# A change to a kernel

A Trainium2 kernel in raw Bass. Each change is traced through the code before it is run; then its result is given, and at the end why.

## The inputs

The reference program's inputs, by name, type and shape:

~~~text
r_dense_features: float32 [512, 128]
ids: int32 [512, 26]
tbl_0: float32 [1000, 128]
tbl_1: float32 [1000, 128]
tbl_2: float32 [125000, 128]
tbl_3: float32 [1000, 128]
tbl_4: float32 [12500, 128]
tbl_5: float32 [12500, 128]
tbl_6: float32 [1000, 128]
tbl_7: float32 [1250, 128]
tbl_8: float32 [1000, 128]
tbl_9: float32 [12500, 128]
tbl_10: float32 [12500, 128]
tbl_11: float32 [1000, 128]
tbl_12: float32 [1000, 128]
tbl_13: float32 [1250, 128]
tbl_14: float32 [1000, 128]
tbl_15: float32 [1000, 128]
tbl_16: float32 [1000, 128]
tbl_17: float32 [12500, 128]
tbl_18: float32 [1000, 128]
tbl_19: float32 [12500, 128]
tbl_20: float32 [1000, 128]
tbl_21: float32 [1250, 128]
tbl_22: float32 [1250, 128]
tbl_23: float32 [1250, 128]
tbl_24: float32 [12500, 128]
tbl_25: float32 [1250, 128]
W_top1: float32 [607, 512]
b_top1: float32 [512]
W_top2: float32 [512, 256]
b_top2: float32 [256]
W_top3: float32 [256, 1]
~~~

## The kernel

This version passes the check below.

~~~python
from contextlib import ExitStack
import numpy as np
import concourse.bass as bass
from concourse import mybir
P = 128
QUAD = 32
BATCH, DIM, SPARSE = 512, 128, 26
FEATS = SPARSE + 1
TILES = BATCH // P
SLOTS = P // 4
HID1, HID2 = 512, 256
N1, N2 = HID1 // P, HID2 // P
COLS = FEATS - 1
CHUNKS = -(-COLS // 4)
BANK = 512
SLOTS_PER_BANK = 16
GROUP = 4
ONEHOT_TABLES = (0, 1, 3, 6, 8)
ONEHOTS = len(ONEHOT_TABLES)
ROWS = 1000
RCHUNKS = 8
RPARTS = ROWS // RCHUNKS
DVE_CHUNKS = 6
DVE_STEP = 3
FIELD_AT = [0] + [1 + n for n in ONEHOT_TABLES] + [1 + n for n in range(SPARSE) if n not in ONEHOT_TABLES]
GATHERED = list(range(1 + ONEHOTS, FEATS))
GROUPS = [[g for g in range(4 * c + 1, 4 * c + 5) if g in GATHERED] for c in range(CHUNKS)]
GROUPS = [group for group in GROUPS if group]
LAST = TILES - 1
LAST_CUT = 5
STAGES = [(t, 0, CHUNKS) for t in range(LAST)] + [(LAST, 0, LAST_CUT), (LAST, LAST_CUT, CHUNKS)]
BESIDE = (3, 0, 0, 2)
AFTER_LOOKUP = [(), (0, 1), (2,), (3,), ()]
L1_AFTER, L3_AFTER = 1, 3
def last_position(c1):
    return min(4 * c1, COLS)
def copies(stage):
    _, c0, c1 = STAGES[stage]
    return 2 * min(4, last_position(c1) - 4 * c0)
def copies_done(stage):
    return sum(copies(u) for u in range(stage + 1))
def groups_of_stage(stage):
    t, c0, c1 = STAGES[stage]
    return [g for g, group in enumerate(GROUPS) if 4 * c0 < group[-1] <= last_position(c1)]
def chunk_rows(c):
    return QUAD * (min(4, COLS - 4 * c) - 1) + FEATS - 1
def tower(nc, dense, ids, oh_ids, tables, w_inter, w_dense, b1, w2, b2, w3, out):
    fp32, fp32r, i32 = mybir.dt.float32, mybir.dt.float32r, mybir.dt.int32
    ALU, ACT = mybir.AluOpType, mybir.ActivationFunctionType
    with ExitStack() as ctx:
        def sb(name, shape, dt=fp32):
            return ctx.enter_context(nc.sbuf_tensor(name, shape, dt))
        def pb(name, cols):
            return ctx.enter_context(nc.psum_tensor(name, [P, cols], fp32))
        def sem(name):
            return ctx.enter_context(nc.semaphore(name))
        ids_sb = sb("ids_sb", [P, TILES * SPARSE], i32)
        oh_ids_rows = sb("oh_ids_rows", [ONEHOTS, BATCH], i32)
        oh_ids_r = sb("oh_ids_r", [ONEHOTS, BATCH], fp32r)
        row_pick = sb("row_pick", [ONEHOTS, ONEHOTS, RPARTS], fp32r)
        oh_ids_sb = sb("oh_ids_sb", [RPARTS, ONEHOTS, BATCH], i32)
        rowno_i = sb("rowno_i", [RPARTS, RCHUNKS], i32)
        rowno = sb("rowno", [RPARTS, RCHUNKS])
        minus_rowno = sb("minus_rowno", [RPARTS, RCHUNKS])
        id_off = sb("id_off", [RPARTS, BATCH])
        table_sb = sb("table_sb", [RPARTS, 3, RCHUNKS * DIM])
        table_hi = sb("table_hi", [RPARTS, 2, RCHUNKS * DIM], fp32r)
        table_lo = sb("table_lo", [RPARTS, 2, RCHUNKS * DIM], fp32r)
        onehot = sb("onehot", [RPARTS, RCHUNKS, BATCH], fp32r)
        dense_sb = sb("dense_sb", [P, TILES, DIM])
        gathered = sb("gathered", [P, TILES, len(GATHERED), DIM])
        featT = sb("featT", [P, BATCH, FEATS])
        zT = sb("zT", [P, CHUNKS, BATCH])
        w_inter_sb = sb("w_inter_sb", [P, CHUNKS, HID1])
        w_dense_sb = sb("w_dense_sb", [P, 2, HID1])
        w_dsum = sb("w_dsum", [P, HID1])
        w2_sb = sb("w2_sb", [P, N1, HID2])
        w3_sb = sb("w3_sb", [P, N2])
        b1_sb = sb("b1_sb", [P, N1])
        b2_sb = sb("b2_sb", [P, N2])
        h1 = sb("h1", [P, N1, P])
        h2 = sb("h2", [P, N2, P])
        y_sb = sb("y_sb", [1, BATCH])
        ident = sb("ident", [P, P])
        fill_ps = [pb(f"fill_ps{i}", BANK) for i in range(2)]
        gram_ps = [pb(f"gram_ps{i}", 2 * BANK) for i in range(2)]
        h1_ps = pb("h1_ps", BANK)
        h2_ps = pb("h2_ps", BANK)
        ids_in = sem("ids_in")
        dense_in = sem("dense_in")
        table_in = [sem(f"table_in{k}") for k in range(ONEHOTS)]
        oh_ids_in = [sem(f"oh_ids_in{i}") for i in range(2)]
        oh_rows_in = sem("oh_rows_in")
        oh_rows_ready = sem("oh_rows_ready")
        row_pick_ready = sem("row_pick_ready")
        rowno_int = sem("rowno_int")
        minus_ready = sem("minus_ready")
        rowno_ready = sem("rowno_ready")
        hi_ready = sem("hi_ready")
        lo_ready = sem("lo_ready")
        ids_psum = sem("ids_psum")
        onehot_dve = sem("onehot_dve")
        onehot_act = sem("onehot_act")
        id_off_ready = sem("id_off_ready")
        onehot_used = sem("onehot_used")
        lookup_read = sem("lookup_read")
        w_inter_in = sem("w_inter_in")
        w_dense_in = sem("w_dense_in")
        w2_in = sem("w2_in")
        small_in = sem("small_in")
        rows_in = [[sem(f"rows_in{t}_{g}") for g in range(len(GROUPS))] for t in range(TILES)]
        ident_zero = sem("ident_zero")
        ident_ready = sem("ident_ready")
        zT_zeroed = sem("zT_zeroed")
        dsum_ready = sem("dsum_ready")
        filled = [sem(f"filled{i}") for i in range(2)]
        fill_read = [sem(f"fill_read{i}") for i in range(2)]
        gram_ready = sem("gram_ready")
        z_dve = sem("z_dve")
        z_act = sem("z_act")
        h1_psum = sem("h1_psum")
        h1_ready = sem("h1_ready")
        h1_act = sem("h1_act")
        h2_psum = sem("h2_psum")
        h2_ready = sem("h2_ready")
        y_psum = sem("y_psum")
        y_ready = sem("y_ready")
        out_done = sem("out_done")
        block = ctx.enter_context(nc.Block())
        def fill_no(t, g):
            return 1 + t * len(GROUPS) + g
        def dve_reads(t, g):
            return fill_no(t, g) % 2 == 0 and not transposed_early(t, g)
        def fills_of_bank(bank, upto):
            return (upto - bank + 1) // 2
        def transposed(n):
            return n // 2 + 1
        def lookup_ps(k):
            return gram_ps[k % 2][:, 0:BATCH]
        def group_source(bank, g):
            n = len(GROUPS[g])
            return fill_ps[bank][:, 0:n * P].rearrange("d (f b) -> d b f", f=n)
        def group_target(t, g):
            first = GROUPS[g][0]
            return featT[:, t * P:(t + 1) * P, first:first + len(GROUPS[g])]
        def z_source(stage, j, q):
            _, c0, c1 = STAGES[stage]
            rows = last_position(c1)
            view = gram_ps[stage % 2][QUAD * j:QUAD * j + rows, :].rearrange("i (k w) -> i k w", k=2)
            view = view[:, :, 0:SLOTS_PER_BANK * COLS].rearrange("i k (s g) -> i k s g", g=COLS)
            return view[:, :, :, 4 * c0 + q:rows:4].rearrange("i k s c -> i c k s")
        def z_target(stage, j, q):
            t, c0, c1 = STAGES[stage]
            rows = last_position(c1)
            c1 = c0 + len(range(4 * c0 + q, rows, 4))
            b0 = t * P + j * SLOTS
            return zT[QUAD * q:QUAD * q + rows, c0:c1, b0:b0 + SLOTS].rearrange("i c (k s) -> i c k s", k=2)
        def transposed_early(t, g):
            return t == 0 and any(g in groups for groups in AFTER_LOOKUP)
        def quadrants(stage):
            return range(copies(stage) // 2)
        def layer1_ps(t, n):
            if t == LAST and n >= N1 // 2:
                return gram_ps[len(STAGES) % 2][:, (n - N1 // 2) * P:(n - N1 // 2 + 1) * P]
            return h1_ps[:, n * P:(n + 1) * P]
        def oh_ids_ps(k):
            return (h1_ps, h2_ps)[k % 2][0:RPARTS, :]
        @block.sync
        def _(sp):
            def load_table(k):
                if k >= 3:
                    sp.wait_ge(hi_ready, k - 2)
                    sp.wait_ge(lo_ready, k - 2)
                rows = tables[ONEHOT_TABLES[k]].rearrange("(p c) d -> p (c d)", c=RCHUNKS)
                sp.dma_start(table_sb[:, k % 3, :], rows).then_inc(table_in[k], 16)
            sp.dma_start(ids_sb[:, :], ids).then_inc(ids_in, 16)
            load_table(0)
            sp.dma_start(oh_ids_sb[:, 0, :], oh_ids[0].partition_broadcast(RPARTS)).then_inc(oh_ids_in[0], 16)
            load_table(1)
            sp.dma_start(oh_ids_sb[:, 1:, :], oh_ids[1:].partition_broadcast(RPARTS)).then_inc(oh_ids_in[1], 16)
            sp.dma_start(dense_sb[:, :, :], dense.rearrange("(t p) d -> p t d", p=P)).then_inc(dense_in, 16)
            for k in range(2, ONEHOTS):
                load_table(k)
            sp.dma_start(w_dense_sb[:, :, :], w_dense).then_inc(w_dense_in, 16)
            sp.dma_start(w_inter_sb[:, :, :], w_inter).then_inc(w_inter_in, 16)
            sp.dma_start(w2_sb[:, :, :], w2.rearrange("(k p) n -> p k n", p=P)).then_inc(w2_in, 16)
            sp.dma_start(w3_sb[:, :], w3).then_inc(small_in, 16)
            sp.dma_start(b1_sb[:, :], b1).then_inc(small_in, 16)
            sp.dma_start(b2_sb[:, :], b2).then_inc(small_in, 16)
            sp.wait_ge(y_ready, TILES)
            sp.dma_start(out.rearrange("b a -> a b"), y_sb[:, :]).then_inc(out_done, 16)
            sp.wait_ge(out_done, 16)
        @block.gpsimd
        def _(pool):
            pool.memset(ident[:, :], 0.0).then_inc(ident_zero, 1)
            pool.iota(rowno_i[:, :], pattern=[[1, RCHUNKS]], base=0, channel_multiplier=RCHUNKS) \
                .then_inc(rowno_int, 1)
            pool.wait_ge(ident_zero, 1)
            pool.affine_select(out=ident[:, :], in_=ident[:, :], compare_op=ALU.not_equal, fill=1.0,
                               base=0, pattern=[[-1, P]], channel_multiplier=1).then_inc(ident_ready, 1)
            pool.wait_ge(ids_in, 16)
            for t in range(TILES):
                for g, group in enumerate(GROUPS):
                    for pos in group:
                        table = FIELD_AT[pos] - 1
                        col = t * SPARSE + table
                        pool.indirect_dma_start(
                            out=gathered[:, t, pos - GATHERED[0], :], out_offset=None, in_=tables[table],
                            in_offset=bass.IndirectOffsetOnAxis(ap=ids_sb[:, col:col + 1], axis=0),
                        ).then_inc(rows_in[t][g], 16)
        @block.scalar
        def _(act):
            act.dma_start(oh_ids_rows[:, :], oh_ids).then_inc(oh_rows_in, 16)
            def onehot_to_featT(k):
                act.wait_ge(onehot_used, RCHUNKS * (k + 1))
                nc.scalar.activation(featT[:, :, 1 + k], lookup_ps(k), ACT.Copy).then_inc(lookup_read, 1)
            def fill_to_featT(t, g):
                n = fill_no(t, g)
                if not dve_reads(t, g):
                    act.wait_ge(filled[n % 2], transposed(n))
                    nc.scalar.activation(group_target(t, g), group_source(n % 2, g), ACT.Copy) \
                        .then_inc(fill_read[n % 2], 1)
            def products_to_zT(stage):
                act.wait_ge(gram_ready, stage + 1)
                for j in (2, 3):
                    for q in quadrants(stage):
                        nc.scalar.activation(z_target(stage, j, q), z_source(stage, j, q), ACT.Copy) \
                            .then_inc(z_act, 1)
            def hidden1_last_half():
                act.wait_ge(h1_psum, LAST + 2)
                for n in range(N1 // 2, N1):
                    nc.scalar.activation(h1[:, n, :], layer1_ps(LAST, n), ACT.Relu, bias=b1_sb[:, n:n + 1]) \
                        .then_inc(h1_act, 1)
            def hidden2(t):
                act.wait_ge(h2_psum, t + 1)
                for n in range(N2):
                    nc.scalar.activation(h2[:, n, :], h2_ps[:, n * P:(n + 1) * P], ACT.Relu,
                                         bias=b2_sb[:, n:n + 1]).then_inc(h2_ready, 1)
            def high_parts(k):
                act.wait_ge(table_in[k], 16)
                if k >= 2:
                    act.wait_ge(onehot_used, RCHUNKS * (k - 1))
                nc.scalar.activation(table_hi[:, k % 2, :], table_sb[:, k % 3, :], ACT.Copy).then_inc(hi_ready, 1)
            act.wait_ge(rowno_int, 1)
            nc.scalar.activation(minus_rowno[:, :], rowno_i[:, :], ACT.Copy, scale=-1.0).then_inc(minus_ready, 1)
            act.wait_ge(oh_rows_in, 16)
            nc.scalar.activation(oh_ids_r[:, :], oh_ids_rows[:, :], ACT.Copy).then_inc(oh_rows_ready, 1)
            high_parts(0)
            act.wait_ge(minus_ready, 1)
            for k in range(ONEHOTS):
                act.wait_ge(oh_ids_in[min(k, 1)], 16)
                for c in range(DVE_CHUNKS, RCHUNKS):
                    done = k * (RCHUNKS - DVE_CHUNKS) + c - DVE_CHUNKS
                    if done:
                        act.wait_ge(onehot_act, done)
                    nc.scalar.activation(id_off[:, :], oh_ids_sb[:, k, :], ACT.Abs,
                                         bias=minus_rowno[:, c:c + 1]).then_inc(id_off_ready, 1)
                    if k > 0:
                        act.wait_ge(onehot_used, RCHUNKS * (k - 1) + c + 1)
                    act.wait_ge(id_off_ready, done + 1)
                    nc.scalar.activation(onehot[:, c, :], id_off[:, :], ACT.Relu, bias=1.0, scale=-1.0) \
                        .then_inc(onehot_act, 1)
                if k + 1 < ONEHOTS:
                    high_parts(k + 1)
                if k == 1:
                    act.wait_ge(filled[0], 1)
                    nc.scalar.activation(featT[:, :, 0], fill_ps[0][:, :], ACT.Copy).then_inc(fill_read[0], 1)
                if k >= 1:
                    onehot_to_featT(k - 1)
                    for g in AFTER_LOOKUP[k - 1]:
                        fill_to_featT(0, g)
            onehot_to_featT(ONEHOTS - 1)
            for g in AFTER_LOOKUP[ONEHOTS - 1]:
                fill_to_featT(0, g)
            act.wait_ge(small_in, 48)
            act.wait_ge(zT_zeroed, 2)
            for stage, (t, c0, c1) in enumerate(STAGES):
                for g in groups_of_stage(stage):
                    if not transposed_early(t, g):
                        fill_to_featT(t, g)
                products_to_zT(stage)
                if t > 0 and c0 == 0:
                    hidden2(t - 1)
            hidden1_last_half()
            hidden2(LAST)
        @block.vector
        def _(dve):
            def fill_to_featT(t, g):
                n = fill_no(t, g)
                if dve_reads(t, g):
                    dve.wait_ge(filled[0], transposed(n))
                    nc.vector.tensor_copy(group_target(t, g), group_source(0, g)).then_inc(fill_read[0], 1)
            def products_to_zT(stage):
                dve.wait_ge(gram_ready, stage + 1)
                for j in (0, 1):
                    for q in quadrants(stage):
                        nc.vector.tensor_copy(z_target(stage, j, q), z_source(stage, j, q)).then_inc(z_dve, 1)
            def hidden1(t):
                dve.wait_ge(h1_psum, t + 1)
                for n in range(N1 // 2 if t == LAST else N1):
                    nc.vector.tensor_scalar(h1[:, n, :], layer1_ps(t, n), b1_sb[:, n:n + 1], 0.0,
                                            ALU.add, ALU.max).then_inc(h1_ready, 1)
            def scores(t):
                dve.wait_ge(y_psum, t + 1)
                nc.vector.tensor_copy(y_sb[0:1, t * P:(t + 1) * P], h2_ps[0:1, N2 * P:(N2 + 1) * P]) \
                    .then_inc(y_ready, 1)
            nc.vector.memset(zT[:, :, 0:LAST * P], 0.0).then_inc(zT_zeroed, 1)
            dve.wait_ge(ident_ready, 1)
            of_pick = [ONEHOTS, ONEHOTS, RPARTS]
            nc.vector.tensor_copy(row_pick[:, :, :], ident[0:ONEHOTS, 0:ONEHOTS].unsqueeze(2).to_broadcast(of_pick)) \
                .then_inc(row_pick_ready, 1)
            dve.wait_ge(rowno_int, 1)
            nc.vector.tensor_copy(rowno[:, :], rowno_i[:, :]).then_inc(rowno_ready, 1)
            dve.wait_ge(rowno_ready, 1)
            for k in range(ONEHOTS):
                dve.wait_ge(ids_psum, k + 1)
                for c in range(0, DVE_CHUNKS, DVE_STEP):
                    if k > 0:
                        dve.wait_ge(onehot_used, RCHUNKS * (k - 1) + c + DVE_STEP)
                    of_step = [RPARTS, DVE_STEP, BATCH]
                    nc.vector.tensor_tensor(onehot[:, c:c + DVE_STEP, :],
                                            oh_ids_ps(k).unsqueeze(1).to_broadcast(of_step),
                                            rowno[:, c:c + DVE_STEP].unsqueeze(2).to_broadcast(of_step),
                                            ALU.is_equal).then_inc(onehot_dve, DVE_STEP)
                    if c == 0:
                        dve.wait_ge(hi_ready, k + 1)
                        nc.vector.tensor_tensor(table_lo[:, k % 2, :], table_sb[:, k % 3, :],
                                                table_hi[:, k % 2, :].bitcast(fp32), ALU.subtract) \
                            .then_inc(lo_ready, 1)
            nc.vector.memset(zT[:, :, LAST * P:], 0.0).then_inc(zT_zeroed, 1)
            dve.wait_ge(w_dense_in, 16)
            nc.vector.tensor_tensor(w_dsum[:, :], w_dense_sb[:, 0, :], w_dense_sb[:, 1, :], ALU.add) \
                .then_inc(dsum_ready, 1)
            dve.wait_ge(small_in, 48)
            dve.wait_ge(zT_zeroed, 2)
            for stage, (t, c0, c1) in enumerate(STAGES):
                for g in groups_of_stage(stage):
                    if not transposed_early(t, g):
                        fill_to_featT(t, g)
                    if t > 1 and g == L3_AFTER:
                        scores(t - 2)
                if t > 0 and c0 == 0:
                    hidden1(t - 1)
                products_to_zT(stage)
            scores(LAST - 1)
            hidden1(LAST)
            scores(LAST)
        @block.tensor
        def _(pe):
            def lookup(k):
                if k >= 2:
                    pe.wait_ge(lookup_read, k - 1)
                pe.wait_ge(lo_ready, k + 1)
                pe.wait_ge(hi_ready, k + 1)
                for c in range(RCHUNKS):
                    rows = slice(c * DIM, (c + 1) * DIM)
                    if c < DVE_CHUNKS:
                        pe.wait_ge(onehot_dve, DVE_CHUNKS * k + c + 1)
                    else:
                        pe.wait_ge(onehot_act, (RCHUNKS - DVE_CHUNKS) * k + c + 1 - DVE_CHUNKS)
                    nc.tensor.matmul(lookup_ps(k), table_hi[:, k % 2, rows], onehot[:, c, :],
                                     start=(c == 0), stop=False)
                    last = nc.tensor.matmul(lookup_ps(k), table_lo[:, k % 2, rows], onehot[:, c, :],
                                            start=False, stop=(c == RCHUNKS - 1))
                    last.then_inc(onehot_used, 1)
            def spread_ids(k):
                if k == 0:
                    pe.wait_ge(row_pick_ready, 1)
                    pe.wait_ge(oh_rows_ready, 1)
                if k >= 2:
                    pe.wait_ge(onehot_dve, DVE_CHUNKS * (k - 1))
                nc.tensor.matmul(oh_ids_ps(k), row_pick[:, k, :], oh_ids_r[:, :], start=True, stop=True) \
                    .then_inc(ids_psum, 1)
            def fill(t, g):
                n = fill_no(t, g)
                pe.wait_ge(rows_in[t][g], 16 * len(GROUPS[g]))
                if n >= 2:
                    pe.wait_ge(fill_read[n % 2], n // 2)
                for i, pos in enumerate(GROUPS[g]):
                    last = nc.tensor.transpose(fill_ps[n % 2][:, i * P:(i + 1) * P],
                                               gathered[:, t, pos - GATHERED[0], :], ident[:, :])
                last.then_inc(filled[n % 2], 1)
            def fills_in_featT(upto):
                for bank in range(2):
                    pe.wait_ge(fill_read[bank], fills_of_bank(bank, upto))
            def products_start(stage):
                t, c0, c1 = STAGES[stage]
                fills_in_featT(fill_no(t, groups_of_stage(stage)[-1]) + 1)
                if stage == 0:
                    pe.wait_ge(lookup_read, ONEHOTS)
                if stage >= 2:
                    pe.wait_ge(z_dve, copies_done(stage - 2))
                    pe.wait_ge(z_act, copies_done(stage - 2))
            def products(stage, part):
                t, c0, c1 = STAGES[stage]
                rows, first = last_position(c1), 4 * c0
                for s in range(part * SLOTS // N1, (part + 1) * SLOTS // N1):
                    col = BANK * (s // SLOTS_PER_BANK) + COLS * (s % SLOTS_PER_BANK)
                    for j in range(4):
                        b = t * P + j * SLOTS + s
                        last = nc.tensor.matmul(
                            gram_ps[stage % 2][QUAD * j:QUAD * j + rows, col + first:col + rows],
                            featT[:, b, 0:rows], featT[:, b, 1 + first:1 + rows], start=True, stop=True)
                if part == N1 - 1:
                    last.then_inc(gram_ready, 1)
            def layer1_start(stage):
                t, c0, c1 = STAGES[stage]
                if stage == 0:
                    pe.wait_ge(dsum_ready, 1)
                    pe.wait_ge(w_inter_in, 16)
                pe.wait_ge(z_dve, copies_done(stage))
                pe.wait_ge(z_act, copies_done(stage))
                if t > 0 and c0 == 0:
                    pe.wait_ge(h1_ready, N1 * t)
            def layer1(stage, n):
                t, c0, c1 = STAGES[stage]
                tile = slice(t * P, (t + 1) * P)
                units = slice(n * P, (n + 1) * P)
                if c0 == 0:
                    nc.tensor.matmul(layer1_ps(t, n), w_dsum[:, units], featT[:, tile, 0],
                                     start=(n == 0 or (t == LAST and n == N1 // 2)),
                                     stop=False, skip_group_check=True)
                for c in range(c0, c1):
                    k = chunk_rows(c)
                    last = nc.tensor.matmul(layer1_ps(t, n), w_inter_sb[0:k, c, units], zT[0:k, c, tile],
                                            start=False, stop=(c == CHUNKS - 1), skip_group_check=True)
                if c1 == CHUNKS and (n == N1 - 1 or (t == LAST and n == N1 // 2 - 1)):
                    last.then_inc(h1_psum, 1)
            def layer1_before(stage):
                layer1_start(stage)
                for n in range(N1 - BESIDE[stage]):
                    layer1(stage, n)
            def layer2(t):
                if t == 0:
                    pe.wait_ge(w2_in, 16)
                if t > 0:
                    pe.wait_ge(y_ready, t)
                for half in range(2):
                    if half == 0 or t < LAST:
                        pe.wait_ge(h1_ready, N1 * t + (half + 1) * N1 // 2)
                    else:
                        pe.wait_ge(h1_act, N1 // 2)
                    for n in range(N2):
                        for k in range(half * N1 // 2, (half + 1) * N1 // 2):
                            last = nc.tensor.matmul(h2_ps[:, n * P:(n + 1) * P], w2_sb[:, k, n * P:(n + 1) * P],
                                                    h1[:, k, :], start=(n == 0 and k == 0), stop=(k == N1 - 1),
                                                    skip_group_check=True)
                last.then_inc(h2_psum, 1)
            def layer3(t):
                if t == 0:
                    pe.wait_ge(small_in, 48)
                pe.wait_ge(h2_ready, N2 * (t + 1))
                for k in range(N2):
                    last = nc.tensor.matmul(h2_ps[0:1, N2 * P:(N2 + 1) * P], w3_sb[:, k:k + 1], h2[:, k, :],
                                            start=(k == 0), stop=(k == N2 - 1))
                last.then_inc(y_psum, 1)
            spread_ids(0)
            for k in range(ONEHOTS):
                if k + 1 < ONEHOTS:
                    spread_ids(k + 1)
                lookup(k)
                if k == 0:
                    pe.wait_ge(ident_ready, 1)
                    pe.wait_ge(dense_in, 16)
                    for t in range(TILES):
                        last = nc.tensor.transpose(fill_ps[0][:, t * P:(t + 1) * P], dense_sb[:, t, :], ident[:, :])
                    last.then_inc(filled[0], 1)
                for g in AFTER_LOOKUP[k]:
                    fill(0, g)
            for stage, (t, c0, c1) in enumerate(STAGES):
                for g in groups_of_stage(stage):
                    if not transposed_early(t, g):
                        fill(t, g)
                    if t > 0 and g == L1_AFTER:
                        layer1_before(stage - 1)
                    if t > 1 and g == L3_AFTER:
                        layer3(t - 2)
                if t == LAST and c0 > 0:
                    layer1_before(stage - 1)
                products_start(stage)
                for part in range(N1):
                    if stage > 0 and part >= N1 - BESIDE[stage - 1]:
                        layer1(stage - 1, part)
                    products(stage, part)
                if t > 0 and c0 == 0:
                    layer2(t - 1)
            layer3(LAST - 1)
            layer1_start(len(STAGES) - 1)
            for n in range(N1):
                layer1(len(STAGES) - 1, n)
            layer2(LAST)
            layer3(LAST)
def first_layer_layout(w1):
    w = np.zeros((P, CHUNKS, HID1), w1.dtype)
    for g in range(1, FEATS):
        c, q = divmod(g - 1, 4)
        for i in range(g):
            lo, hi = sorted((FIELD_AT[i], FIELD_AT[g]))
            pair = lo * FEATS - lo * (lo + 1) // 2 + (hi - lo - 1)
            w[QUAD * q + i, c] = w1[DIM + pair]
    return w
def kernel(**inputs):
    import numpy as _np
    import concourse.bacc as _bacc
    from concourse import mybir as _mybir
    from concourse.bass_utils import run_bass_kernel_spmd as _run
    arr = {k: _np.ascontiguousarray(v) for k, v in inputs.items()}
    w1 = arr["W_top1"]
    data = {
        "dense": arr["r_dense_features"],
        "ids": _np.ascontiguousarray(arr["ids"].reshape(TILES, P, SPARSE).transpose(1, 0, 2).reshape(P, -1)),
        **{f"tbl_{n}": arr[f"tbl_{n}"] for n in range(SPARSE)},
        "oh_ids": _np.ascontiguousarray(arr["ids"][:, list(ONEHOT_TABLES)].T),
        "w_inter": first_layer_layout(w1),
        "w_dense": _np.ascontiguousarray(_np.stack([w1[:DIM], w1[-DIM:]], axis=1)),
        "b1": _np.ascontiguousarray(arr["b_top1"].reshape(N1, P).T),
        "w2": arr["W_top2"],
        "b2": _np.ascontiguousarray(arr["b_top2"].reshape(N2, P).T),
        "w3": _np.ascontiguousarray(arr["W_top3"].reshape(N2, P).T),
    }
    nc = _bacc.Bacc("TRN2", target_bir_lowering=False, num_devices=1)
    ap = {k: nc.dram_tensor(k, v.shape, _mybir.dt.from_np(v.dtype), kind="ExternalInput").ap()
          for k, v in data.items()}
    out = nc.dram_tensor("scores", (BATCH, 1), _mybir.dt.float32, kind="ExternalOutput").ap()
    tower(nc, ap["dense"], ap["ids"], ap["oh_ids"], [ap[f"tbl_{n}"] for n in range(SPARSE)], ap["w_inter"], ap["w_dense"],
          ap["b1"], ap["w2"], ap["b2"], ap["w3"], out)
    r = _run(nc, [data], core_ids=[0])
    return r.results[0]["scores"]
~~~

## The check

Each version is built for the chip and then run in the instruction-level simulator with its race detector on. The run must end, and the outputs must be finite and agree with the reference within bounds. A version can fail by a data race, a semaphore race, a deadlock, NaN or inf, wrong values, a read of memory that it has not written, or a refusal by the build. The simulator fills memory that was never written with NaN and refuses most reads of bytes that still belong to an earlier tile.

## Change 1, to the kernel above

~~~diff
--- before.py
+++ after.py
@@ -15,11 +15,14 @@
 BANK = 512
 SLOTS_PER_BANK = 16
 GROUP = 4
-ONEHOT_TABLES = (0, 1, 3, 6, 8)
+ONEHOT_TABLES = (0, 1, 3, 6, 8, 11, 12, 14, 15, 16)
 ONEHOTS = len(ONEHOT_TABLES)
 ROWS = 1000
 RCHUNKS = 8
-RPARTS = ROWS // RCHUNKS
+PADDED = P * RCHUNKS
+RAW_BUFS = 3
+ROW_BUFS = 3
+SPLIT_BUFS = 3
 DVE_CHUNKS = 6
 DVE_STEP = 3
 FIELD_AT = [0] + [1 + n for n in ONEHOT_TABLES] + [1 + n for n in range(SPARSE) if n not in ONEHOT_TABLES]
@@ -30,7 +33,9 @@
 LAST_CUT = 5
 STAGES = [(t, 0, CHUNKS) for t in range(LAST)] + [(LAST, 0, LAST_CUT), (LAST, LAST_CUT, CHUNKS)]
 BESIDE = (3, 0, 0, 2)
-AFTER_LOOKUP = [(), (0, 1), (2,), (3,), ()]
+AFTER_LOOKUP = [[(0, 0), (0, 1)], [(0, 2)], [(0, 3), (0, 4)], [(1, 0)], [(1, 1)], [(1, 2)], [(1, 3), (1, 4)],
+                [(2, 0)], [(2, 1)], [(2, 2)]]
+EARLY = [fill for fills in AFTER_LOOKUP for fill in fills]
 L1_AFTER, L3_AFTER = 1, 3
 def last_position(c1):
     return min(4 * c1, COLS)
@@ -57,23 +62,22 @@
         ids_sb = sb("ids_sb", [P, TILES * SPARSE], i32)
         oh_ids_rows = sb("oh_ids_rows", [ONEHOTS, BATCH], i32)
         oh_ids_r = sb("oh_ids_r", [ONEHOTS, BATCH], fp32r)
-        row_pick = sb("row_pick", [ONEHOTS, ONEHOTS, RPARTS], fp32r)
-        oh_ids_sb = sb("oh_ids_sb", [RPARTS, ONEHOTS, BATCH], i32)
-        rowno_i = sb("rowno_i", [RPARTS, RCHUNKS], i32)
-        rowno = sb("rowno", [RPARTS, RCHUNKS])
-        minus_rowno = sb("minus_rowno", [RPARTS, RCHUNKS])
-        id_off = sb("id_off", [RPARTS, BATCH])
-        table_sb = sb("table_sb", [RPARTS, 3, RCHUNKS * DIM])
-        table_hi = sb("table_hi", [RPARTS, 2, RCHUNKS * DIM], fp32r)
-        table_lo = sb("table_lo", [RPARTS, 2, RCHUNKS * DIM], fp32r)
-        onehot = sb("onehot", [RPARTS, RCHUNKS, BATCH], fp32r)
+        row_pick = sb("row_pick", [ONEHOTS, ONEHOTS, P], fp32r)
+        rowno_i = sb("rowno_i", [P, RCHUNKS], i32)
+        rowno = sb("rowno", [P, RCHUNKS])
+        minus_rowno = sb("minus_rowno", [P, RCHUNKS])
+        id_off = sb("id_off", [P, RCHUNKS - DVE_CHUNKS, BATCH])
+        table_sb = sb("table_sb", [P, RAW_BUFS, RCHUNKS * DIM])
+        table_hi = sb("table_hi", [P, SPLIT_BUFS, RCHUNKS * DIM], fp32r)
+        table_lo = sb("table_lo", [P, SPLIT_BUFS, RCHUNKS * DIM], fp32r)
+        onehot = sb("onehot", [P, 2, RCHUNKS, BATCH], fp32r)
         dense_sb = sb("dense_sb", [P, TILES, DIM])
-        gathered = sb("gathered", [P, TILES, len(GATHERED), DIM])
+        gathered = sb("gathered", [P, ROW_BUFS, len(GATHERED), DIM])
         featT = sb("featT", [P, BATCH, FEATS])
+        denseT = sb("denseT", [P, BATCH])
         zT = sb("zT", [P, CHUNKS, BATCH])
         w_inter_sb = sb("w_inter_sb", [P, CHUNKS, HID1])
         w_dense_sb = sb("w_dense_sb", [P, 2, HID1])
-        w_dsum = sb("w_dsum", [P, HID1])
         w2_sb = sb("w2_sb", [P, N1, HID2])
         w3_sb = sb("w3_sb", [P, N2])
         b1_sb = sb("b1_sb", [P, N1])
@@ -89,7 +93,6 @@
         ids_in = sem("ids_in")
         dense_in = sem("dense_in")
         table_in = [sem(f"table_in{k}") for k in range(ONEHOTS)]
-        oh_ids_in = [sem(f"oh_ids_in{i}") for i in range(2)]
         oh_rows_in = sem("oh_rows_in")
         oh_rows_ready = sem("oh_rows_ready")
         row_pick_ready = sem("row_pick_ready")
@@ -98,7 +101,8 @@
         rowno_ready = sem("rowno_ready")
         hi_ready = sem("hi_ready")
         lo_ready = sem("lo_ready")
-        ids_psum = sem("ids_psum")
+        ids_for_dve = sem("ids_for_dve")
+        ids_for_act = sem("ids_for_act")
         onehot_dve = sem("onehot_dve")
         onehot_act = sem("onehot_act")
         id_off_ready = sem("id_off_ready")
@@ -113,6 +117,7 @@
         ident_ready = sem("ident_ready")
         zT_zeroed = sem("zT_zeroed")
         dsum_ready = sem("dsum_ready")
+        denseT_ready = sem("denseT_ready")
         filled = [sem(f"filled{i}") for i in range(2)]
         fill_read = [sem(f"fill_read{i}") for i in range(2)]
         gram_ready = sem("gram_ready")
@@ -130,13 +135,15 @@
         def fill_no(t, g):
             return 1 + t * len(GROUPS) + g
         def dve_reads(t, g):
-            return fill_no(t, g) % 2 == 0 and not transposed_early(t, g)
+            return fill_no(t, g) % 2 == 0
         def fills_of_bank(bank, upto):
             return (upto - bank + 1) // 2
         def transposed(n):
             return n // 2 + 1
         def lookup_ps(k):
-            return gram_ps[k % 2][:, 0:BATCH]
+            return gram_ps[k // 2 % 2][:, k % 2 * BANK:k % 2 * BANK + BATCH]
+        def lookup_pair(pair):
+            return gram_ps[pair % 2][:, :].rearrange("d (f b) -> d b f", f=2)
         def group_source(bank, g):
             n = len(GROUPS[g])
             return fill_ps[bank][:, 0:n * P].rearrange("d (f b) -> d b f", f=n)
@@ -156,37 +163,35 @@
             b0 = t * P + j * SLOTS
             return zT[QUAD * q:QUAD * q + rows, c0:c1, b0:b0 + SLOTS].rearrange("i c (k s) -> i c k s", k=2)
         def transposed_early(t, g):
-            return t == 0 and any(g in groups for groups in AFTER_LOOKUP)
+            return (t, g) in EARLY
         def quadrants(stage):
             return range(copies(stage) // 2)
         def layer1_ps(t, n):
             if t == LAST and n >= N1 // 2:
                 return gram_ps[len(STAGES) % 2][:, (n - N1 // 2) * P:(n - N1 // 2 + 1) * P]
             return h1_ps[:, n * P:(n + 1) * P]
-        def oh_ids_ps(k):
-            return (h1_ps, h2_ps)[k % 2][0:RPARTS, :]
         @block.sync
         def _(sp):
             def load_table(k):
-                if k >= 3:
-                    sp.wait_ge(hi_ready, k - 2)
-                    sp.wait_ge(lo_ready, k - 2)
+                if k >= RAW_BUFS:
+                    sp.wait_ge(hi_ready, k - RAW_BUFS + 1)
+                    sp.wait_ge(lo_ready, k - RAW_BUFS + 1)
                 rows = tables[ONEHOT_TABLES[k]].rearrange("(p c) d -> p (c d)", c=RCHUNKS)
-                sp.dma_start(table_sb[:, k % 3, :], rows).then_inc(table_in[k], 16)
+                sp.dma_start(table_sb[:, k % RAW_BUFS, :], rows).then_inc(table_in[k], 16)
             sp.dma_start(ids_sb[:, :], ids).then_inc(ids_in, 16)
             load_table(0)
-            sp.dma_start(oh_ids_sb[:, 0, :], oh_ids[0].partition_broadcast(RPARTS)).then_inc(oh_ids_in[0], 16)
             load_table(1)
-            sp.dma_start(oh_ids_sb[:, 1:, :], oh_ids[1:].partition_broadcast(RPARTS)).then_inc(oh_ids_in[1], 16)
             sp.dma_start(dense_sb[:, :, :], dense.rearrange("(t p) d -> p t d", p=P)).then_inc(dense_in, 16)
-            for k in range(2, ONEHOTS):
+            for k in range(2, 7):
                 load_table(k)
             sp.dma_start(w_dense_sb[:, :, :], w_dense).then_inc(w_dense_in, 16)
-            sp.dma_start(w_inter_sb[:, :, :], w_inter).then_inc(w_inter_in, 16)
-            sp.dma_start(w2_sb[:, :, :], w2.rearrange("(k p) n -> p k n", p=P)).then_inc(w2_in, 16)
             sp.dma_start(w3_sb[:, :], w3).then_inc(small_in, 16)
             sp.dma_start(b1_sb[:, :], b1).then_inc(small_in, 16)
             sp.dma_start(b2_sb[:, :], b2).then_inc(small_in, 16)
+            for k in range(7, ONEHOTS):
+                load_table(k)
+            sp.dma_start(w_inter_sb[:, :, :], w_inter).then_inc(w_inter_in, 16)
+            sp.dma_start(w2_sb[:, :, :], w2.rearrange("(k p) n -> p k n", p=P)).then_inc(w2_in, 16)
             sp.wait_ge(y_ready, TILES)
             sp.dma_start(out.rearrange("b a -> a b"), y_sb[:, :]).then_inc(out_done, 16)
             sp.wait_ge(out_done, 16)
@@ -200,20 +205,24 @@
                                base=0, pattern=[[-1, P]], channel_multiplier=1).then_inc(ident_ready, 1)
             pool.wait_ge(ids_in, 16)
             for t in range(TILES):
+                if t >= ROW_BUFS:
+                    for bank in range(2):
+                        pool.wait_ge(filled[bank], fills_of_bank(bank, fill_no(t - ROW_BUFS, len(GROUPS) - 1) + 1))
                 for g, group in enumerate(GROUPS):
                     for pos in group:
                         table = FIELD_AT[pos] - 1
                         col = t * SPARSE + table
                         pool.indirect_dma_start(
-                            out=gathered[:, t, pos - GATHERED[0], :], out_offset=None, in_=tables[table],
+                            out=gathered[:, t % ROW_BUFS, pos - GATHERED[0], :], out_offset=None, in_=tables[table],
                             in_offset=bass.IndirectOffsetOnAxis(ap=ids_sb[:, col:col + 1], axis=0),
                         ).then_inc(rows_in[t][g], 16)
         @block.scalar
         def _(act):
             act.dma_start(oh_ids_rows[:, :], oh_ids).then_inc(oh_rows_in, 16)
-            def onehot_to_featT(k):
-                act.wait_ge(onehot_used, RCHUNKS * (k + 1))
-                nc.scalar.activation(featT[:, :, 1 + k], lookup_ps(k), ACT.Copy).then_inc(lookup_read, 1)
+            def pair_to_featT(pair):
+                act.wait_ge(onehot_used, RCHUNKS * 2 * (pair + 1))
+                nc.scalar.activation(featT[:, :, 1 + 2 * pair:3 + 2 * pair], lookup_pair(pair), ACT.Copy) \
+                    .then_inc(lookup_read, 2)
             def fill_to_featT(t, g):
                 n = fill_no(t, g)
                 if not dve_reads(t, g):
@@ -238,9 +247,9 @@
                                          bias=b2_sb[:, n:n + 1]).then_inc(h2_ready, 1)
             def high_parts(k):
                 act.wait_ge(table_in[k], 16)
-                if k >= 2:
-                    act.wait_ge(onehot_used, RCHUNKS * (k - 1))
-                nc.scalar.activation(table_hi[:, k % 2, :], table_sb[:, k % 3, :], ACT.Copy).then_inc(hi_ready, 1)
+                if k >= SPLIT_BUFS:
+                    act.wait_ge(onehot_used, RCHUNKS * (k - SPLIT_BUFS + 1))
+                nc.scalar.activation(table_hi[:, k % SPLIT_BUFS, :], table_sb[:, k % RAW_BUFS, :], ACT.Copy).then_inc(hi_ready, 1)
             act.wait_ge(rowno_int, 1)
             nc.scalar.activation(minus_rowno[:, :], rowno_i[:, :], ACT.Copy, scale=-1.0).then_inc(minus_ready, 1)
             act.wait_ge(oh_rows_in, 16)
@@ -248,30 +257,31 @@
             high_parts(0)
             act.wait_ge(minus_ready, 1)
             for k in range(ONEHOTS):
-                act.wait_ge(oh_ids_in[min(k, 1)], 16)
+                act.wait_ge(ids_for_act, k + 1)
+                if k >= 1:
+                    act.wait_ge(onehot_act, (RCHUNKS - DVE_CHUNKS) * k)
                 for c in range(DVE_CHUNKS, RCHUNKS):
-                    done = k * (RCHUNKS - DVE_CHUNKS) + c - DVE_CHUNKS
-                    if done:
-                        act.wait_ge(onehot_act, done)
-                    nc.scalar.activation(id_off[:, :], oh_ids_sb[:, k, :], ACT.Abs,
+                    nc.scalar.activation(id_off[:, c - DVE_CHUNKS, :], h2_ps[:, :], ACT.Abs,
                                          bias=minus_rowno[:, c:c + 1]).then_inc(id_off_ready, 1)
-                    if k > 0:
-                        act.wait_ge(onehot_used, RCHUNKS * (k - 1) + c + 1)
-                    act.wait_ge(id_off_ready, done + 1)
-                    nc.scalar.activation(onehot[:, c, :], id_off[:, :], ACT.Relu, bias=1.0, scale=-1.0) \
-                        .then_inc(onehot_act, 1)
+                if k >= 2:
+                    act.wait_ge(onehot_used, RCHUNKS * (k - 1))
+                act.wait_ge(id_off_ready, (RCHUNKS - DVE_CHUNKS) * (k + 1))
+                nc.scalar.activation(onehot[:, k % 2, DVE_CHUNKS:, :], id_off[:, :, :], ACT.Relu, bias=1.0, scale=-1.0) \
+                    .then_inc(onehot_act, RCHUNKS - DVE_CHUNKS)
                 if k + 1 < ONEHOTS:
                     high_parts(k + 1)
                 if k == 1:
                     act.wait_ge(filled[0], 1)
+                    nc.scalar.activation(denseT[:, :], fill_ps[0][:, :], ACT.Copy).then_inc(denseT_ready, 1)
                     nc.scalar.activation(featT[:, :, 0], fill_ps[0][:, :], ACT.Copy).then_inc(fill_read[0], 1)
+                if k >= 2 and k % 2 == 0:
+                    pair_to_featT(k // 2 - 1)
                 if k >= 1:
-                    onehot_to_featT(k - 1)
-                    for g in AFTER_LOOKUP[k - 1]:
-                        fill_to_featT(0, g)
-            onehot_to_featT(ONEHOTS - 1)
-            for g in AFTER_LOOKUP[ONEHOTS - 1]:
-                fill_to_featT(0, g)
+                    for t, g in AFTER_LOOKUP[k - 1]:
+                        fill_to_featT(t, g)
+            for t, g in AFTER_LOOKUP[ONEHOTS - 1]:
+                fill_to_featT(t, g)
+            pair_to_featT(ONEHOTS // 2 - 1)
             act.wait_ge(small_in, 48)
             act.wait_ge(zT_zeroed, 2)
             for stage, (t, c0, c1) in enumerate(STAGES):
@@ -306,30 +316,33 @@
                     .then_inc(y_ready, 1)
             nc.vector.memset(zT[:, :, 0:LAST * P], 0.0).then_inc(zT_zeroed, 1)
             dve.wait_ge(ident_ready, 1)
-            of_pick = [ONEHOTS, ONEHOTS, RPARTS]
+            of_pick = [ONEHOTS, ONEHOTS, P]
             nc.vector.tensor_copy(row_pick[:, :, :], ident[0:ONEHOTS, 0:ONEHOTS].unsqueeze(2).to_broadcast(of_pick)) \
                 .then_inc(row_pick_ready, 1)
             dve.wait_ge(rowno_int, 1)
             nc.vector.tensor_copy(rowno[:, :], rowno_i[:, :]).then_inc(rowno_ready, 1)
             dve.wait_ge(rowno_ready, 1)
             for k in range(ONEHOTS):
-                dve.wait_ge(ids_psum, k + 1)
+                dve.wait_ge(ids_for_dve, k + 1)
+                if k >= 2:
+                    dve.wait_ge(onehot_used, RCHUNKS * (k - 1))
                 for c in range(0, DVE_CHUNKS, DVE_STEP):
-                    if k > 0:
-                        dve.wait_ge(onehot_used, RCHUNKS * (k - 1) + c + DVE_STEP)
-                    of_step = [RPARTS, DVE_STEP, BATCH]
-                    nc.vector.tensor_tensor(onehot[:, c:c + DVE_STEP, :],
-                                            oh_ids_ps(k).unsqueeze(1).to_broadcast(of_step),
+                    of_step = [P, DVE_STEP, BATCH]
+                    nc.vector.tensor_tensor(onehot[:, k % 2, c:c + DVE_STEP, :],
+                                            h1_ps[:, :].unsqueeze(1).to_broadcast(of_step),
                                             rowno[:, c:c + DVE_STEP].unsqueeze(2).to_broadcast(of_step),
                                             ALU.is_equal).then_inc(onehot_dve, DVE_STEP)
-                    if c == 0:
-                        dve.wait_ge(hi_ready, k + 1)
-                        nc.vector.tensor_tensor(table_lo[:, k % 2, :], table_sb[:, k % 3, :],
-                                                table_hi[:, k % 2, :].bitcast(fp32), ALU.subtract) \
-                            .then_inc(lo_ready, 1)
+                dve.wait_ge(hi_ready, k + 1)
+                nc.vector.tensor_tensor(table_lo[:, k % SPLIT_BUFS, :], table_sb[:, k % RAW_BUFS, :],
+                                        table_hi[:, k % SPLIT_BUFS, :].bitcast(fp32), ALU.subtract).then_inc(lo_ready, 1)
+                if k >= 1:
+                    for t, g in AFTER_LOOKUP[k - 1]:
+                        fill_to_featT(t, g)
+            for t, g in AFTER_LOOKUP[ONEHOTS - 1]:
+                fill_to_featT(t, g)
             nc.vector.memset(zT[:, :, LAST * P:], 0.0).then_inc(zT_zeroed, 1)
             dve.wait_ge(w_dense_in, 16)
-            nc.vector.tensor_tensor(w_dsum[:, :], w_dense_sb[:, 0, :], w_dense_sb[:, 1, :], ALU.add) \
+            nc.vector.tensor_tensor(w_dense_sb[:, 0, :], w_dense_sb[:, 0, :], w_dense_sb[:, 1, :], ALU.add) \
                 .then_inc(dsum_ready, 1)
             dve.wait_ge(small_in, 48)
             dve.wait_ge(zT_zeroed, 2)
@@ -348,8 +361,8 @@
         @block.tensor
         def _(pe):
             def lookup(k):
-                if k >= 2:
-                    pe.wait_ge(lookup_read, k - 1)
+                if k >= 4:
+                    pe.wait_ge(lookup_read, k // 2 * 2 - 2)
                 pe.wait_ge(lo_ready, k + 1)
                 pe.wait_ge(hi_ready, k + 1)
                 for c in range(RCHUNKS):
@@ -357,20 +370,24 @@
                     if c < DVE_CHUNKS:
                         pe.wait_ge(onehot_dve, DVE_CHUNKS * k + c + 1)
                     else:
-                        pe.wait_ge(onehot_act, (RCHUNKS - DVE_CHUNKS) * k + c + 1 - DVE_CHUNKS)
-                    nc.tensor.matmul(lookup_ps(k), table_hi[:, k % 2, rows], onehot[:, c, :],
+                        pe.wait_ge(onehot_act, (RCHUNKS - DVE_CHUNKS) * (k + 1))
+                    nc.tensor.matmul(lookup_ps(k), table_hi[:, k % SPLIT_BUFS, rows], onehot[:, k % 2, c, :],
                                      start=(c == 0), stop=False)
-                    last = nc.tensor.matmul(lookup_ps(k), table_lo[:, k % 2, rows], onehot[:, c, :],
+                    last = nc.tensor.matmul(lookup_ps(k), table_lo[:, k % SPLIT_BUFS, rows], onehot[:, k % 2, c, :],
                                             start=False, stop=(c == RCHUNKS - 1))
                     last.then_inc(onehot_used, 1)
             def spread_ids(k):
                 if k == 0:
                     pe.wait_ge(row_pick_ready, 1)
                     pe.wait_ge(oh_rows_ready, 1)
-                if k >= 2:
-                    pe.wait_ge(onehot_dve, DVE_CHUNKS * (k - 1))
-                nc.tensor.matmul(oh_ids_ps(k), row_pick[:, k, :], oh_ids_r[:, :], start=True, stop=True) \
-                    .then_inc(ids_psum, 1)
+                else:
+                    pe.wait_ge(onehot_dve, DVE_CHUNKS * k)
+                nc.tensor.matmul(h1_ps[:, :], row_pick[:, k, :], oh_ids_r[:, :], start=True, stop=True) \
+                    .then_inc(ids_for_dve, 1)
+                if k > 0:
+                    pe.wait_ge(id_off_ready, (RCHUNKS - DVE_CHUNKS) * k)
+                nc.tensor.matmul(h2_ps[:, :], row_pick[:, k, :], oh_ids_r[:, :], start=True, stop=True) \
+                    .then_inc(ids_for_act, 1)
             def fill(t, g):
                 n = fill_no(t, g)
                 pe.wait_ge(rows_in[t][g], 16 * len(GROUPS[g]))
@@ -378,7 +395,7 @@
                     pe.wait_ge(fill_read[n % 2], n // 2)
                 for i, pos in enumerate(GROUPS[g]):
                     last = nc.tensor.transpose(fill_ps[n % 2][:, i * P:(i + 1) * P],
-                                               gathered[:, t, pos - GATHERED[0], :], ident[:, :])
+                                               gathered[:, t % ROW_BUFS, pos - GATHERED[0], :], ident[:, :])
                 last.then_inc(filled[n % 2], 1)
             def fills_in_featT(upto):
                 for bank in range(2):
@@ -407,6 +424,7 @@
                 t, c0, c1 = STAGES[stage]
                 if stage == 0:
                     pe.wait_ge(dsum_ready, 1)
+                    pe.wait_ge(denseT_ready, 1)
                     pe.wait_ge(w_inter_in, 16)
                 pe.wait_ge(z_dve, copies_done(stage))
                 pe.wait_ge(z_act, copies_done(stage))
@@ -417,7 +435,7 @@
                 tile = slice(t * P, (t + 1) * P)
                 units = slice(n * P, (n + 1) * P)
                 if c0 == 0:
-                    nc.tensor.matmul(layer1_ps(t, n), w_dsum[:, units], featT[:, tile, 0],
+                    nc.tensor.matmul(layer1_ps(t, n), w_dense_sb[:, 0, units], denseT[:, tile],
                                      start=(n == 0 or (t == LAST and n == N1 // 2)),
                                      stop=False, skip_group_check=True)
                 for c in range(c0, c1):
@@ -465,8 +483,8 @@
                     for t in range(TILES):
                         last = nc.tensor.transpose(fill_ps[0][:, t * P:(t + 1) * P], dense_sb[:, t, :], ident[:, :])
                     last.then_inc(filled[0], 1)
-                for g in AFTER_LOOKUP[k]:
-                    fill(0, g)
+                for t, g in AFTER_LOOKUP[k]:
+                    fill(t, g)
             for stage, (t, c0, c1) in enumerate(STAGES):
                 for g in groups_of_stage(stage):
                     if not transposed_early(t, g):
@@ -509,7 +527,9 @@
     data = {
         "dense": arr["r_dense_features"],
         "ids": _np.ascontiguousarray(arr["ids"].reshape(TILES, P, SPARSE).transpose(1, 0, 2).reshape(P, -1)),
-        **{f"tbl_{n}": arr[f"tbl_{n}"] for n in range(SPARSE)},
+        **{f"tbl_{n}": arr[f"tbl_{n}"] for n in range(SPARSE) if n not in ONEHOT_TABLES},
+        **{f"tbl_{n}": _np.concatenate([arr[f"tbl_{n}"], _np.zeros((PADDED - ROWS, DIM), arr[f"tbl_{n}"].dtype)])
+           for n in ONEHOT_TABLES},
         "oh_ids": _np.ascontiguousarray(arr["ids"][:, list(ONEHOT_TABLES)].T),
         "w_inter": first_layer_layout(w1),
         "w_dense": _np.ascontiguousarray(_np.stack([w1[:DIM], w1[-DIM:]], axis=1)),
~~~

### Trace

1. Hunks in order.
 - Constants: ten one-hot tables, PADDED 1024, ring depths of 3, `AFTER_LOOKUP` as (t, g) pairs, `EARLY`. `L1_AFTER, L3_AFTER = 1, 3` is unchanged.
 - Buffers: `row_pick`, `rowno*`, `id_off`, `table_*` and `onehot` reshaped; `gathered` a ring of 3; `denseT` added; `w_dsum` and `oh_ids_sb` dropped.
 - Semaphores: `ids_for_dve`, `ids_for_act`, `denseT_ready`.
 - Helpers: `dve_reads`, `lookup_ps`, `lookup_pair`, `transposed_early`.
 - SP: load order. Pool: ring wait.
 - ACT: ids from `h2_ps`, paired copies, `denseT`. DVE: ids from `h1_ps`, early fills, in-place dense sum.
 - PE: lookup waits, two id spreads, ring index, dense operand.
 - Host: zero-padded tables.

2. SBUF bytes per partition: ids and oh rows 416+2048+2048; row_pick 5120; rowno trio 96; id_off 4096; tables 3×12288; onehot 32768; dense 2048; gathered 24576; featT 55296; denseT 2048; zT 14336; w_inter 14336; w_dense 4096; w2 4096; w3 and biases 32; h1 2048; h2 1024; y 2048; ident 512. The total is 209952, against about 208 KiB = 212992 usable by the Trainium skill's SBUF page. It fits by about 2,800 bytes. PSUM is unchanged at 8 banks.

3. Groups under the new constants. GATHERED is 11..26. The chunks give [11,12], [13..16], [17..20], [21..24], [25,26]: five groups, with last positions 12, 16, 20, 24, 26. The old list 6..26 gave six groups with last positions 8, 12, 16, 20, 24, 26. Fill numbers are now 1+5t+g. Early fills run 1..13, in order; the dense transpose takes number 0.

4. Early rounds: can PE and ACT block each other? After lookup(0), PE does the dense transpose, fill 1 and fill 2. Fill 2 waits `fill_read[0] >= 1`, raised by ACT's `featT[:, :, 0]` copy at k=1. ACT at k=1 needs `ids_for_act` 2, from `spread_ids(1)`, which PE issues before lookup(0) and which needs `onehot_dve` 6 and `id_off_ready` 2, both from k=0. It proceeds.
 DVE reads fill 2 at k=1 after `lo_ready` 2. At k=2, ACT's `pair_to_featT(0)` waits `onehot_used` 16, met by lookup(1), whose inputs are all from k<=1. lookup(4) waits `lookup_read` 2 (pair 0, ACT k=2); lookup(9) waits 6 (pair 2, ACT k=6). Pair 4 gives 10, which `products_start(0)` wants. No cycle here.

5. Ring overwrites. `onehot[:, k % 2]` is rewritten at k after `onehot_used >= 8*(k-1)`, so lookup k-2 is done. `table_hi` at k=3 waits 8, so lookup 0 is done; at k=9 it waits 56, so lookup 6 is done. `table_lo` follows `hi_ready`. SP reloads `table_sb` at k=3 after hi and lo of table 0. `id_off` at k waits `onehot_act` 2k. The rings are ordered.

6. `gathered` slot 0 is rewritten for t=3. Pool waits `fills_of_bank(bank, 6)`: 3 on each bank, meaning dense, 2, 4 and 1, 3, 5. Those are all of t=0's transposes, so the slot is free and the counts are reachable early.

7. New operands. `h1_ps` is read only by DVE and `h2_ps` only by ACT in the lookup phase; the next spread waits `onehot_dve >= 6k` and `id_off_ready >= 2k`. A pair copy reads two banks of one `gram_ps` while the following lookups use the other. `denseT` is written by ACT before the `fill_read` copy, and layer 1 waits `denseT_ready` 1. Its read of `fill_ps[0]` precedes the signalling read on ACT, whose queue the PSUM page calls strict FIFO. The in-place dense sum writes each element at its own address, then `dsum_ready`. Padding rows are zeros, so the 1024-row reads are finite.

8. Main stages: which groups belong to which stage? Stages 0 to 2 have `last_position(7)` = 26, so g = 0..4. Stage 3 is (3, 0, 5): `last_position(5)` = 20, so g = 0, 1, 2. Stage 4 is (3, 5, 7): 20 < last <= 26, so g = 3, 4. In the old version g=3 ended at 20 and belonged to stage 3. Does anything hang on g=3 being there?

9. `if t > 1 and g == L3_AFTER:` drives `layer3(t - 2)` on PE and `scores(t - 2)` on DVE. At stage 2, g=3: layer3(0) and scores(0), so `y_psum` 1 and `y_ready` 1. At stage 3 g never equals 3, so neither call is made. At stage 4, g=3: layer3(1) and scores(1).

10. PE order around stage 3: early-skipped or real fills, `layer1_before(2)` at g=1, products, then `layer2(t - 1)` with t=3, c0=0, thus layer2(2). Its first act is `pe.wait_ge(y_ready, t)` with t=2. `y_ready` is raised only by `scores`; its value is 1 from scores(0). Stage 2's layer2(1) asked for 1 and was satisfied.

11. Who can raise it to 2? DVE must run scores(1), reached at stage 4 g=3, and it first waits `y_psum >= 2`. The second `y_psum` increment comes from layer3(1), which PE issues at stage 4 g=3, after layer2(2) in its own stream. PE waits for DVE, DVE waits for PE. ACT cannot help: it only increments other semaphores. DVE could also be held at fill (3,3) or (3,4), but that too waits on PE. The cycle is closed on every schedule.

12. Could the earlier scores cover it? `scores(LAST - 1)` and `scores(LAST)` come after the stage loop, and layer3(2) likewise. No other increment of `y_ready` exists.

13. Weighing: space, rings, banks and early counts close. The regrouping moved g=3 out of stage 3 while `L3_AFTER` stayed at 3, so layer2(2) waits for `y_ready` 2 ahead of the only layer3(1). The forecast is a hang before any score of the last tiles, certain rather than schedule-dependent.

Verdict before the run: it deadlocks (chance of passing: 3 in 100).

### Result

The version deadlocked.

~~~text
DeadlockException: Deadlock detected!
simulate(): machine quiescent with 29 timeline(s) still parked — deadlock:
  core 0 I-1715: parked on SemWait { wait: SyncWait { sync_type: semaphore, id: 169, ant_name: Some("y_ready"), wait_mode: sem_ge_imm, wait_value: Some(2), wait_reg: None }, receive_overhead_ns: 12 }
  core 0 I-1938: parked on SemWait { wait: SyncWait { sync_type: semaphore, id: 96, ant_name: Some("barrier_Pool_Activation_PE_DVE_SP_gather"), wait_mode: sem_ge_imm, wait_value: Some(4), wait_reg: None }, receive_overhead_ns: 8 }
  core 0 I-468: parked on SemWait { wait: SyncWait { sync_type: semaphore, id: 166, ant_name: Some("h2_psum"), wait_mode: sem_ge_imm, wait_value: Some(3), wait_reg: None }, receive_overhead_ns: 8 }
[cut]
~~~

## Trying a fix

Steps 8 to 12 found this fault. `y_ready` at `Some(2)` is the PE wait opening layer2(2); `h2_psum` at `Some(3)` is ACT's hidden2(2), which needs layer2(2). The rest is cut. `L3_AFTER` must name a group in stages 2 and 3: 2 does, on both engines.

~~~diff
--- before.py
+++ after.py
@@ -37,5 +37,5 @@
                 [(2, 0)], [(2, 1)], [(2, 2)]]
 EARLY = [fill for fills in AFTER_LOOKUP for fill in fills]
-L1_AFTER, L3_AFTER = 1, 3
+L1_AFTER, L3_AFTER = 1, 2
 def last_position(c1):
     return min(4 * c1, COLS)
~~~

At stage 3, g=2, layer3(1) needs `h2_ready` 4, which ACT supplies at the end of stage 2; scores(1) then raises `y_ready` to 2 before layer2(2). At stage 2 the calls still run, since the early-fill skip covers only the fill. Stage 4 no longer calls them, and layer3(2) keeps its place after the loop. No space or count changes. The remaining risk is a race or wrong value in the tail that the hang hid. Chance of passing: 90 in 100.

The patched version passed the check.

The run confirms the repair in the simulator; the patched version was not run on a chip. The patch cures the fault: layer3(1) and scores(1) come before layer2(2) again. It gives up no part of the change; at stage 2, layer3(0) and scores(0) now come before fill (2,3). Groups 0 and 1 also stand in stages 2 and 3, so they are other candidates, not run.

## Why change 1 failed

A wait must not stand, in one in-order stream, ahead of the work that its only source on another engine waits for; the code's order on PE and DVE gives this rule. Before the change there were six groups, and g = 3 ended at 20, inside stage (3, 0, 5), which kept the calls ahead of the wait. The Trainium skill's page on debugging hangs lists unsatisfiable waits as a cause, so a chip would hang too.

The trace in hindsight. The forecast before the first run was right. Steps 8 to 11 decided it, by moving g = 3 out of stage 3 and finding layer3(1) behind layer2(2) on PE. Step 11 is false where it says "DVE could also be held at fill (3,3) or (3,4)": fill (3,3) is number 1+15+3 = 19, odd, so `dve_reads` is false and DVE skips it, while (3,4), number 20, comes after scores(1). DVE stops at `y_psum` 2. The byte total 209952 recounts. The patched version passes with every other line kept, so the simulator raises nothing against the rings and banks of steps 2 to 7; no chip run shows them.

To carry over. When a change alters the number or the bounds of the groups, recompute which stage holds each group index that a constant such as `L3_AFTER` names, and check that the calls hung on it still come before the waits that need them.
